# A change to a kernel

A Trainium2 kernel in raw Bass. Each change is traced through the code before it is run; then its result is given, and at the end why.

## The inputs

From the reference program:

~~~python
kernel_name = 'mk_sandwich_d1_jaxref_r4_401f01'
_drawn_inputs = setup_inputs
def setup_inputs(seed: int=0):
    np.random.seed(seed)
    _w = jnp.asarray
    def _L0_attn_setup():
        import jax, jax.numpy as jnp
        import numpy as np
        EMBED_DIM = 256
        NUM_HEADS = 16
        HEAD_DIM = EMBED_DIM // NUM_HEADS
        BATCH = 2
        SEQ = 512
        key = jax.random.key(seed)
        ks = jax.random.split(key, 9)
        f16 = jnp.float16
        def w(k):
            return (jax.random.normal(k, (EMBED_DIM, EMBED_DIM), dtype=jnp.float32) * 0.02).astype(f16)
        def b(k):
            return (jax.random.normal(k, (EMBED_DIM,), dtype=jnp.float32) * 0.02).astype(f16)
        hidden = (jax.random.normal(ks[0], (BATCH, SEQ, EMBED_DIM), dtype=jnp.float32) * 0.5).astype(f16)
        return {'hidden_states': hidden, 'wq': w(ks[1]), 'bq': b(ks[2]), 'wk': w(ks[3]), 'bk': b(ks[4]), 'wv': w(ks[5]), 'bv': b(ks[6]), 'wo': w(ks[7]), 'bo': b(ks[8])}
    _L0_attn_in = _L0_attn_setup()
    def _L0_ffn_setup():
        import jax, jax.numpy as jnp
        import numpy as np
        D, F, E, K = (256, 688, 8, 2)
        key = jax.random.key(seed)
        k0, k1, k2, k3, k4 = jax.random.split(key, 5)
        s = 0.02
        x = jax.random.normal(k0, (2, 128, D), jnp.float32)
        Ws = jax.random.normal(k1, (D, E), jnp.float32) * s
        bs = jnp.zeros((E,), jnp.float32)
        Wg = jax.random.normal(k2, (E, D, F), jnp.float32) * s
        Wu = jax.random.normal(k3, (E, D, F), jnp.float32) * s
        Wd = jax.random.normal(k4, (E, F, D), jnp.float32) * s
        return {'x': x, 'Ws': Ws, 'bs': bs, 'Wg': Wg, 'Wu': Wu, 'Wd': Wd}
    _L0_ffn_in = _L0_ffn_setup()
    _d = {'L0_attn_hidden_states': _L0_attn_in['hidden_states'], 'L0_attn_wq': _L0_attn_in['wq'], 'L0_attn_bq': _L0_attn_in['bq'], 'L0_attn_wk': _L0_attn_in['wk'], 'L0_attn_bk': _L0_attn_in['bk'], 'L0_attn_wv': _L0_attn_in['wv'], 'L0_attn_bv': _L0_attn_in['bv'], 'L0_attn_wo': _L0_attn_in['wo'], 'L0_attn_bo': _L0_attn_in['bo'], 'L0_ffn_Ws': _L0_ffn_in['Ws'], 'L0_ffn_bs': _L0_ffn_in['bs'], 'L0_ffn_Wg': _L0_ffn_in['Wg'], 'L0_ffn_Wu': _L0_ffn_in['Wu'], 'L0_ffn_Wd': _L0_ffn_in['Wd']}
    _x0 = _d['L0_attn_hidden_states']
    _d['L0_attn_hidden_states'] = jax.random.normal(jax.random.fold_in(jax.random.key(seed), 1), (8, 512, 256), dtype=_x0.dtype)
    del _x0
    return _d
def setup_inputs(seed=0):
    import zlib
    import numpy as np
    out = dict(_drawn_inputs(seed))
    spreads = {'L0_ffn_bs': (0.0, 0.1)}
    factors = {}
    for name, (base, spread) in spreads.items():
        noise = np.random.default_rng([zlib.crc32(name.encode()), seed]).standard_normal(out[name].shape)
        drawn = base * np.exp(spread * noise) if base else spread * noise
        out[name] = jnp.asarray(drawn.astype(out[name].dtype))
    for name, factor in factors.items():
        out[name] = (out[name] * factor).astype(out[name].dtype)
    return out
~~~

## The kernel

This version passes the check below. Parts that the changes do not touch are left out, as marked.

~~~python
from contextlib import ExitStack
import concourse.bass as bass
from concourse import mybir
ALU = mybir.AluOpType
ACT = mybir.ActivationFunctionType
AX = mybir.AxisListType
F32 = mybir.dt.float32
F16 = mybir.dt.float16
BF16 = mybir.dt.bfloat16
U32 = mybir.dt.uint32
P = 128
B, T, D = 8, 512, 256
H, HD = 16, 16
KD = D // P
QT = T // P
G, J = 4, 4
NT = B * QT
E, F = 8, 688
FC = -(-F // P)
FR = F - (FC - 1) * P
TILES_OF = ((0,), (1, 3), (2,))
FILLS = [(j, tiles) for tiles in TILES_OF for j in range(J)]
S_FILLS = [((j + J // 2) % J, tiles) for tiles in ((2, 0), (1,), (3,)) for j in range(J)]
CUTS = len(TILES_OF)
NF = len(FILLS)
def width(key_tiles):
    return sum(T - P * kt for kt in key_tiles)
P_COL = {(kt, j): sum(width(tiles) for _, tiles in FILLS[:i]) + width(tiles[:m])
         for i, (j, tiles) in enumerate(FILLS) for m, kt in enumerate(tiles)}
P_COLS = sum(width(tiles) for _, tiles in FILLS)
TOP = 2
TS = 2 * P
REGION = B * T + TS
TILES = (TOP * B * T + E * (TS - 1)) // TS
SPARE_TILES = TILES - TOP * B * T // TS
ROWS = E * REGION + (SPARE_TILES + 1) * TS
RESULTS = B * T + (E + SPARE_TILES + 1) * TS
W = D + 4
FIRST_TILE = 4 * G + 2
# ... lines 40 to 45 stand in the diff
GU_UP = (FC - 1) * P
GU_LAST = 2 * GU_UP
GU = GU_LAST + P // 2 + FR
UP_ROWS = GU - GU_LAST
PV_LAG = 7
LN_EPS = 1e-5
LN_EPS16 = 2.0 ** -24 * 168
# ... lines 53 to 61 left out
        self.eng, self.sem, self.spare, self.base, self.n = eng, sem, spare, 0, 0
# ... lines 63 to 73 left out
def build(nc, x, wq, wk, wv, wo, bq, bk, bv, bo, ws, bs, wg, wu, wd, out):
# ... lines 75 to 78 left out
    with outer:
        def sb(stack, name, shape, dt):
            return stack.enter_context(nc.sbuf_tensor(name, shape, dt))
        def sem(name):
            return outer.enter_context(nc.semaphore(name))
        spare = sem("spare")
        bank = [outer.enter_context(nc.psum_tensor(f"bank{i}", [P, 512], F32)) for i in range(8)]
        keep = {
            "ident": sb(outer, "ident", [P, P], F16),
            "gu": [sb(outer, f"gu_part{i}", [P, E * KD * GU], F16) for i in range(2)],
            "wd": [sb(outer, f"wd_part{i}", [P, E * FC * D], F16) for i in range(2)],
            "slot": sb(outer, "slot", [P, QT, TOP], U32),
            "rows": sb(outer, "rows", [P, QT, TOP, W // 2], F32),
# ... lines 92 to 102 left out
        attention(nc, sb, sem, spare, bank, keep, x, wq, wk, wv, wo, bq, bk, bv, bo, ws, bs, wg, wu, wd,
# ... lines 104 to 113 left out
def scatter_rows(gp, keep, xs_dram, part, parts):
    n = TOP * QT
    for i in range(part * n // parts, (part + 1) * n // parts):
# ... lines 117 to 121 left out
def attention(nc, sb, sem, spare, bank, keep, x, wq, wk, wv, wo, bq, bk, bv, bo, ws, bs, wg, wu, wd,
# ... lines 123 to 127 left out
    with stack:
# ... lines 129 to 142 left out
        mask = sb(stack, "mask", [P, T], F16)
        before = sb(stack, "before", [P, P], F16)
# ... lines 145 to 147 left out
        tile_xT = [sb(stack, f"tile_xT{j}", [P, KD, TS], F16) for j in range(2)]
# ... lines 149 to 171 left out
        xnT = sb(stack, "xnT", [P, KD, T], F16)
        qT = sb(stack, "qT", [P, G, T], F16)
        kT = sb(stack, "kT", [P, G, T], F16)
        va = sb(stack, "va", [P, G, QT, J, HD + 1], F16)
        v16 = sb(stack, "v16", [P, QT, J * HD], F16)
        nmax = sb(stack, "nmax", [P, 2, QT, P], F16)
        pT = sb(stack, "pT", [P, P_COLS], F16)
        gap_y = qT[:, 0:2, :].rearrange("p g t -> p (g t)").bitcast(F32).rearrange("p (t d) -> p t d", d=D)
# ... lines 180 to 191 left out
        unused = sb(stack, "unused", [P, 2, T], F16)
        rden = sb(stack, "rden", [P, QT, J], F32)
        att = sb(stack, "att", [P, QT, D], F16)
        attT = sb(stack, "attT", [P, KD, T], F16)
# ... lines 196 to 205 left out
        h1, h2 = [stage[1][:, :].bitcast(F16)[:, part * FC * D:(part + 1) * FC * D].rearrange("p (c n) -> p c n", c=CP)
                  for part in range(2)]
# ... lines 208 to 215 left out
        den = sb(stack, "den", [P, QT], F32)
        wts = sb(stack, "wts", [P, QT, TOP], F32)
        row = sb(stack, "row", [P, QT, E], F32)
        prow = [sb(stack, f"prow{r}", [P, QT, E], F32) for r in range(TOP)]
        slotf = sb(stack, "slotf", [P, QT, TOP], F32)
        rows16 = keep["rows"][:, :, :, :].bitcast(F16)
# ... lines 222 to 227 stand in the diff
        M16, C16 = M_BANK[:, :].bitcast(F16), C_BANK[:, :].bitcast(F16)
        TILE_XT16 = PV_BANK[:, 0:KD * TS // 2].bitcast(F16)
        spares = pT[:, 0:(SPARE_TILES + 1) * (TS // P) * W].rearrange("p (e t w) -> p e t w", t=TS // P, w=W)
        OUT = PV_BANK[:, :].rearrange("p (t j c) -> p t j c", t=QT, j=J)
        LOGITS_OF = [bank_[:, 0:QT * E].rearrange("p (t e) -> p t e", t=QT) for bank_ in (K_BANK, C_BANK)]
        RANKS_OF = [bank_[:, 64:64 + QT * E].rearrange("p (t e) -> p t e", t=QT) for bank_ in (K_BANK, C_BANK)]
# ... lines 234 to 277 left out
        s_mm = sem("s_mm")
        s_max = sem("s_max")
        st_mm = sem("st_mm")
# ... lines 281 to 288 left out
        e1_ready = sem("e1_ready")
        slot_ready = sem("slot_ready")
        cut_ready = sem("cut_ready")
        ids_ready = sem("ids_ready")
        spare_ready = sem("spare_ready")
        copy_ready = sem("copy_ready")
        zeros_out = sem("zeros_out")
# ... lines 296 to 301 stand in the diff
        lo_ready = sem("lo_ready")
        LAST = G * B - 1
        EARLY_AT = ({"q": (1, 2), "k": (3, 4), "v": (5,), "max": (6, 7), "attT": (7, 8), "xnT": (10, 11)},
                    {"q": (1, 2), "k": (3, 4), "v": (5,), "max": (6, 7), "y0": (0,), "y1": (2,)},
                    {"q": (1, 2), "k": (3, 4), "v": (5,), "max": (6, 7), "xn2T": (11,)},
                    {"q": (1, 2), "k": (3, 4), "v": (5,), "max": (6, 7), "logits": (1,), "ranks": (8,)})
        TILE_AT = ({"q": (1,), "k": (3,), "v": (5,), "max": (7,), "attT": (9,), "xnT": (11,)},
# ... lines 309 to 316 left out
        def evicted_at(grp, what):
            if grp >= FIRST_TILE:
                at = grp * NF + steps(grp, what)[-1]
                return at + 1 if what == "v" else at
            return grp * NF + {"q": 3, "k": 5, "v": 7, "max": 8, "attT": 9, "xnT": 11, "y0": 1, "y1": 3, "xn2T": 12}[what]
# ... lines 322 to 338 left out
        FIRST_PLAN = 3
        NB = CP + 1
        def gap_block(m, n):
            gate_bank, up_bank = S_BANK[(CP * m + min(n, CP - 1)) % 2], ST_BANK[(CP * m + min(n, CP - 1)) % 2]
            if n < CP - 1:
                return slice(0, P), n, slice(0, 2 * TS), gate_bank[:, :], up_bank[:, :]
            if n == CP - 1:
                return slice(0, P), n, slice(0, TS), gate_bank[:, 0:TS], gate_bank[:, TS:2 * TS]
            both = up_bank[:, 0:TS]
            return slice(0, FR), CP - 1, slice(TS, 2 * TS), both[0:FR, :], both[P // 2:P // 2 + FR, :]
# ... lines 349 to 353 left out
        AT_NEXT_NORM = ((0, 0), (0, 1), (0, 1), (0, 5), (0, 6))
# ... lines 355 to 362 left out
        def uses_of():
            use, count = {}, [0, 0, 0]
            def add(what, of, home):
                use[what, of] = (home, count[home])
# ... lines 367 to 372 left out
            for grp in range(G * B):
                for i in range(NF):
# ... lines 375 to 377 left out
            early = tuple(count)
# ... lines 379 to 387 left out
        def wait_taken(eng, key):
            home, n = USE[key]
            eng.wait_ge(TAKEN[home], n + 1)
        def filled(key):
            return FILLED[USE[key][0]]
        def taken(key):
            return TAKEN[USE[key][0]]
        def misc(key):
# ... lines 396 to 403 stand in the diff
                return stage[n % 2][:, :]
            return stage[n % 2][:, 0:KD * F]
        def landed(n):
            return sum(16 * (4 if m % 3 == 1 else 1) for m in range(n % 2, n + 1, 2))
        def places(n, part):
            e, which = n // 3, n % 3
            if which == 1:
                return ((keep["wd"][part][:, e * (FC * D):(e + 1) * (FC * D)], stage_of(n)),)
            dst = keep["gu"][part][:, e * (KD * GU):(e + 1) * (KD * GU)].rearrange("p (k c) -> p k c", k=KD)
# ... lines 413 to 416 left out
        with nc.Block() as block:
            @block.sync
            def _(sp):
                def load_x(dst, b, signal):
                    sp.dma_start(dst[:, :, :], x_v[b, :, :, :]).then_inc(signal, 16)
                def load_piece(n):
                    e, which, signal = n // 3, n % 3, piece_in[n % 2]
                    if n >= 2:
                        sp.wait_ge(lo_ready, n - 1)
                    if which == 1:
                        st = stage[n % 2]
                        sp.dma_start(st[:, 0:(FC - 1) * D].rearrange("p (c d) -> p c d", c=FC - 1),
                                     wd[e, 0:(FC - 1) * P, :].rearrange("(c p) d -> p c d", p=P)).then_inc(signal, 16)
                        for at, rows in ((0, FR), (FR, P // 2 - FR), (P // 2, FR)):
                            sp.dma_start(st[at:at + rows, (FC - 1) * D:FC * D],
                                         wd[e, (FC - 1) * P:(FC - 1) * P + rows, :]).then_inc(signal, 16)
                    else:
                        sp.dma_start(stage_of(n).rearrange("p (k f) -> p k f", k=KD),
                                     (wg, None, wu)[which][e, :, :].rearrange("(k p) f -> p k f", p=P)
                                     ).then_inc(signal, 16)
# ... lines 437 to 444 left out
                    row = sp.value_load(table[0:1, 0, n:n + 1], min_val=0, max_val=ROWS - TS)
                    sp.dma_start(xin[:, :, :], xs_dram[bass.ds(row, TS), :].rearrange("(t p) d -> p t d", p=P)
                                 ).then_inc(tile_in, 16)
                def tile_behind(grp):
                    n = grp + 2 - FIRST_TILE
                    if 0 <= n < EARLY_TILES:
                        load_tile(n)
# ... lines 452 to 464 stand in the diff
                        sp.wait_ge(x1_ready, b)
                        sp.dma_start(x1_v[b - 1, :, :, :], x1[:, :, :]).then_inc(x1_out, 16)
                    load_x(xr_sb, b, xr_in)
                    tile_behind(G * b + 2)
                    tile_behind(G * b + 3)
                    pieces(4, 2 * G)
# ... lines 471 to 484 left out
                load_piece(0)
                sp.wait_ge(zero_ready, 1)
                load_piece(1)
# ... lines 488 to 492 left out
                for n in range(2, EARLY + 2):
                    load_piece(n)
# ... lines 495 to 517 left out
            def _(pool):
# ... lines 519 to 525 left out
                ch.link(gp.iota(spare_ids[:, :, :], [[TS, SPARE_TILES + 1], [1, TS // P]],
                                base=B * T + E * TS, channel_multiplier=TS // P, **any_f))
# ... lines 528 to 538 left out
                for part in keep["gu"]:
                    ch.link(gp.memset(part[:, :].rearrange("p (r c) -> p r c", c=GU)[:, :, GU_LAST + FR:GU_LAST + P // 2],
# ... lines 541 to 548 left out
                diagonal = mask[:, T - P:T]
# ... lines 550 to 569 left out
                def cut(grp, c):
                    pool.wait_ge(p_ready, NF * grp + J * (c + 1) + 2)
                    tiles = TILES_OF[c]
                    at = P_COL[tiles[0], 0]
                    banks = pT[:, at:at + J * width(tiles)].rearrange("p (j n) -> p j n", j=J)
                    for kt in tiles:
                        at = P_COL[kt, 0] - P_COL[tiles[0], 0]
                        diagonal = banks[:, :, at:at + P]
                        last = gp.affine_select(out=diagonal, in_=diagonal, compare_op=ALU.is_ge, fill=0.0, base=0,
                                                pattern=[[0, J], [1, P]], channel_multiplier=-1)
# ... lines 580 to 588 left out
                def tile_low(n, m):
                    pool.wait_ge(h1_ready, 4 * n + m + 1)
                    cols = slice(0, 2 * TS) if m < CP - 1 else slice(0, TS)
# ... lines 592 to 605 left out
                def batch(b):
                    first, in_last, scattering = b == 0, b == B - 1, b >= 2
                    for g in range(G):
                        for c in range(CUTS):
                            at = (g, c)
                            if at == (0, 0) and not in_last:
                                rsqrt(1 if first else 3 * b - 1)
# ... lines 613 to 620 left out
                            if at == (1, 1) and not first:
                                rsqrt(3 * b - (1 if in_last else 0))
                            if at == (2, 0) and not first:
                                rsqrt(3 * b + 1 - (1 if in_last else 0))
                            if c < len(PIECES_AT[b, g]):
                                low_part(PIECES_AT[b, g][c])
# ... lines 627 to 632 left out
                for n in range(EARLY):
# ... lines 634 to 654 left out
                gp.iota(pad_ids, [[TS, E], [1, TS // P]], base=B * T, channel_multiplier=TS // P, **any_f
# ... lines 656 to 668 left out
            def _(act):
# ... lines 670 to 676 left out
                def evict(what, of):
                    key = (what, of)
                    if what == "y0" and of:
                        act.wait_ge(x1_out, 16 * of + 16)
                        act.wait_ge(xn2_ready, of)
# ... lines 682 to 686 left out
                    elif what == "q":
                        last = sc.activation(qT[:, of % G, :], misc(key)[:, :], ACT.Identity,
                                             bias=bq_sb[:, of % G:of % G + 1])
                    elif what == "k":
                        last = sc.activation(kT[:, of % G, :], misc(key)[:, :], ACT.Identity,
                                             bias=bk_sb[:, of % G:of % G + 1])
                    elif what == "v":
                        if of:
                            act.wait_ge(v_out, of)
                        last = sc.activation(v16[:, :, :].rearrange("p t c -> p (t c)"), misc(key)[:, 0:QT * J * HD], ACT.Copy)
                    elif what == "max":
                        last = sc.activation(qT[:, of % G, :], misc(key)[:, :], ACT.Copy)
                    else:
                        half = int(what[1])
# ... lines 701 to 707 stand in the diff
                    last.then_inc(hi_ready, 1)
                def scale_stage(n):
                    act.wait_ge(hi_ready, n + 1)
                    sc.activation(stage_of(n), stage_of(n), ACT.Copy, scale=WSCALE).then_inc(scaled_ready, 1)
                def copy_rows(b):
                    act.wait_ge(xn2_ready, b + 1)
                    sc.activation(rows16[:, :, 1, 0:D], xn2, ACT.Copy).then_inc(copy_ready, 1)
                def take_tile_xT(n):
# ... lines 716 to 720 left out
                    sc.activation(tile_xT[n % 2][:, :, :], TILE_XT16.rearrange("p (k t) -> p k t", k=KD), ACT.Copy
                                  ).then_inc(tile_xT_out, 1)
                def tanh(n, c):
                    rows, cols = slice(0, P if c < FC - 1 else FR), slice(TS * (c % 2), TS * (c % 2) + TS)
                    act.wait_ge(up_mm, FC * n + c + 1)
                    if n == 0 and c == 0:
                        act.wait_ge(lo_ready, PIECES)
# ... lines 728 to 733 left out
                def tile_high(n, part):
                    if n == 0 and part == 0:
                        act.wait_ge(rows_cleared, 1)
                    act.wait_ge(hid_ready, FC * n + (2, 4, 5, 6)[part])
                    if n:
                        act.wait_ge(down_mm, CP * (n - 1) + min(part, CP - 1) + 1)
                    rows, m, cols = ((slice(0, P), 0, slice(0, 2 * TS)), (slice(0, P), 1, slice(0, 2 * TS)),
                                     (slice(0, P), 2, slice(0, TS)), (slice(0, FR), 2, slice(TS, 2 * TS)))[part]
# ... lines 742 to 761 left out
                def batch(b, first, in_last):
                    for g in range(G):
                        grp = G * b + g
                        for i, (j, tiles) in enumerate(FILLS):
                            lo, hi = P_COL[tiles[0], j], P_COL[tiles[0], j] + width(tiles)
                            act.wait_ge(st_mm, NF * grp + i + 1)
                            act.wait_ge(pv_mm, NF * grp + i + 1)
                            sc.activation(pT[:, lo:hi], ST_BANK[i % 2][:, 0:hi - lo], ACT.Exp,
                                          scale=1.0 / INV_SCALE).then_inc(p_ready, 1)
                            n = grp - FIRST_TILE
                            if n >= 1 and i == 0:
                                tile_high(n - 1, 3)
                            if n >= 0 and i in (4, 8, 10):
                                tile_high(n, (4, 8, 10).index(i))
                            if n >= 0 and i in AT_UP:
# ... lines 777 to 782 stand in the diff
                                take_tile_xT(n + 1)
                            if (g, i) == (3, 2) and not first:
                                copy_rows(b - 1)
                            if (g, i) == (3, 5) and not first:
                                weight(b - 1)
                            if i in (3, 7) and i // 4 < len(PIECES_AT[b, g]):
                                high_part(PIECES_AT[b, g][i // 4])
                            if i in (4, 8) and i // 4 <= len(PIECES_AT[b, g]):
                                scale_stage(PIECES_AT[b, g][i // 4 - 1])
                evict("xnT", 0)
                for g in range(G - 1):
# ... lines 794 to 799 stand in the diff
                evict("max", 0)
                for n in range(2, EARLY):
                    high_part(n)
                    scale_stage(n)
                act.wait_ge(zeros_out, 16)
                for b in range(B):
                    batch(b, b == 0, b == B - 1)
# ... lines 807 to 849 left out
            def _(dve):
# ... lines 851 to 860 left out
                v.memset(nmax[:, 1, :, :], 0.0).then_inc(pv_mm, NF)
# ... lines 862 to 880 left out
                def bias_v(grp):
# ... lines 882 to 884 left out
                    bias = bv_sb[:, 64 * g:64 * (g + 1)].rearrange("p (j d) -> p j d", j=J)
                    v.tensor_tensor(va[:, g, :, :, 0:HD], v16[:, :, :].rearrange("p t (j d) -> p t j d", j=J),
                                    bias.unsqueeze(1).broadcast_to([P, QT, J, HD]), ALU.add).then_inc(v_out, 1)
                def maxima(grp, g, i):
                    j, tiles = S_FILLS[i]
                    at = 0
                    dve.wait_ge(s_mm, NF * grp + i + 1)
                    for qt in tiles:
                        n = P * (qt + 1)
                        last = v.tensor_tensor_reduce(
                            out=unused[:, i % 2, at:at + n], in0=S_BANK[i % 2][:, at:at + n], in1=mask[:, T - n:T],
                            scale=-1.0, scalar=3.0e38, op0=ALU.add, op1=ALU.min,
                            accum_out=nmax[:, g % 2, qt, 32 * j + HD:32 * j + HD + 1])
                        at += n
                    last.then_inc(s_max, 1)
                def take_att(grp, g):
                    dve.wait_ge(pv_mm, NF * (grp + 2))
                    o = PV_BANK[:, :].rearrange("p (t j c) -> p t j c", t=QT, j=J)
                    ch.link(v.reciprocal(rden[:, :, :], o[:, :, :, HD]))
                    v.tensor_tensor(att[:, :, 64 * g:64 * (g + 1)].rearrange("p t (j d) -> p t j d", j=J), o[:, :, :, 0:HD],
                                    rden[:, :, :].unsqueeze(3).broadcast_to([P, QT, J, HD]), ALU.mult).then_inc(att_out, 1)
# ... lines 906 to 973 left out
                def slots(b, at):
# ... lines 975 to 994 left out
                    elif at == 3:
                        ch.settle()
                        v.tensor_copy(slot[:, :, :], slotf[:, :, :])
                        v.tensor_copy(keep["rows"][:, :, :, :].bitcast(U32)[:, :, :, D // 2], ids[:, :, :])
                        v.tensor_copy(keep["rows"][:, :, :, D // 2 + 1], wts[:, :, :]
                                      ).then_inc(slot_ready, 1)
                        ch.mark(v.tensor_scalar(ids[:, :, :], ids[:, :, :], float(T), None, ALU.add))
                def next_norm(b, n, at, first=False):
                    if at in (0, 1):
                        if at == 0:
                            dve.wait_ge(x_in, 16 * b + 16)
                        norm_stats(x_sb, at)
                    elif at == 2:
                        norm_moments(n)
                    elif at in (3, 4):
                        if at == 3 and not first:
                            wait_filled(dve, ("xnT", b - 1))
                        last = norm_scale(xn, x_sb, n, at - 3)
                        if at == 4:
                            last.then_inc(xn_ready, 1)
# ... lines 1015 to 1047 left out
                def gate(n, c):
                    rows, cols = slice(0, P if c < FC - 1 else FR), slice(TS * (c % 2), TS * (c % 2) + TS)
# ... lines 1050 to 1052 left out
                def product(n, c):
                    rows, cols = slice(0, P if c < FC - 1 else FR), slice(TS * (c % 2), TS * (c % 2) + TS)
# ... lines 1055 to 1058 left out
                def tile_last_low(n):
                    dve.wait_ge(h1_ready, 4 * n + 4)
                    cols = slice(TS, 2 * TS)
                    v.tensor_tensor(h1[P // 2:P // 2 + FR, CP - 1, cols], hid[0:FR, CP - 1, cols],
                                    h1[0:FR, CP - 1, cols], ALU.subtract).then_inc(low_ready, 1)
                def batch(b, first, in_last):
                    for g in range(G):
# ... lines 1066 to 1068 left out
                            wait_filled(dve, ("max", grp))
                        n = grp - FIRST_TILE
                        for i in range(NF):
                            if n >= 0 and i % 2:
                                gate(n, i // 2)
                                product(n, i // 2)
                            if ahead:
# ... lines 1076 to 1082 stand in the diff
                                if g == 1 and not first:
                                    wait_filled(dve, ("attT", b - 1))
                                take_att(grp - 1, (g - 1) % G)
                            for k, at in enumerate(AT_NEXT_NORM):
                                if at == (g, i) and not in_last:
                                    next_norm(b + 1, 1 if first else 3 * b - 1, k)
                            for k, at in enumerate(AT_FINISH):
                                if at == (g, i) and not first:
                                    finish(b - 1, 3 * b - (1 if in_last else 0), k)
                            for k, at in enumerate(AT_PLAN):
                                if at == (g, i) and b >= FIRST_PLAN:
                                    plan(b - FIRST_PLAN, k)
                            for k, at in enumerate(AT_ROUTE):
                                if at == (g, i) and not first:
                                    route(b - 1, k)
                            for k, at in enumerate(AT_SLOTS):
                                if at == (g, i) and not first:
                                    slots(b - 1, k)
# ... lines 1101 to 1107 stand in the diff
                dve.wait_ge(const_ready, 1)
                for g in range(G - 1):
                    bias_v(g)
                dve.wait_ge(pv_mm, NF)
                for i in range(NF):
                    maxima(0, 0, i)
                for i in range(NF):
# ... lines 1115 to 1123 left out
                for at in range(len(AT_PLAN)):
                    plan(B - FIRST_PLAN, at)
# ... lines 1126 to 1192 left out
            def _(pe):
                mm = nc.tensor.matmul
# ... lines 1195 to 1198 left out
                def transpose4(key, src, halves):
# ... lines 1200 to 1202 left out
                    for k in halves:
                        for t in range(QT):
                            last = nc.tensor.transpose(target[:, T * k + P * t:T * k + P * (t + 1)],
# ... lines 1206 to 1208 left out
                def project(key, weights, halves):
                    if 0 in halves:
                        wait_free(key)
                    for k in halves:
                        last = mm(misc(key)[:, :], weights[:, k, key[1] % G, :], xnT[:, k, :],
                                  start=(k == 0), stop=(k == KD - 1))
                    if KD - 1 in halves:
                        last.then_inc(filled(key), 1)
                def project_v(grp):
                    key, g = ("v", grp), grp % G
                    wait_free(key)
                    for t in range(QT):
                        for k in range(KD):
# ... lines 1222 to 1241 stand in the diff
                    g = grp % G
                    if half == 0:
                        pe.wait_ge(s_max, NF * (grp + 1))
                        wait_free(("max", grp))
                        mm(Q_BANK[:, :], ident[:, :], qT[:, g, :], start=True, stop=False)
                    else:
                        for t in range(QT):
                            last = mm(Q_BANK[:, P * t:P * (t + 1)], nmax[:, g % 2, t, :], ident[:, :],
                                      start=False, stop=(t == QT - 1))
                        last.then_inc(q_filled, 1)
                def values(grp, i):
                    g = grp % G
                    j, tiles = FILLS[i]
# ... lines 1255 to 1258 left out
                    if j == 0:
                        pe.wait_ge(cut_ready, CUTS * grp + i // J + 1)
                    for kt in tiles:
                        for qt in range(kt, QT):
                            at = P_COL[kt, j] + P * (qt - kt)
                            last = mm(OUT[:, qt, j, 0:HD + 1], pT[:, at:at + P], va[:, g, kt, j, :],
                                      start=(i == 0 and qt == 0), stop=(i == NF - 1 and qt == QT - 1))
                    last.then_inc(pv_mm, 1)
                def project_out(b, half):
# ... lines 1268 to 1270 left out
                    for t in (2 * half, 2 * half + 1):
                        for k in range(KD):
                            last = mm(misc(key)[:, D * (t % 2):D * (t % 2 + 1)], attT[:, k, P * t:P * (t + 1)],
                                      wo_sb[:, k, :], start=(k == 0), stop=(k == KD - 1))
                    last.then_inc(filled(key), 1)
                def logits(b):
# ... lines 1277 to 1279 left out
                    for t in range(QT):
                        for s in range(3 * KD):
                            last = mm(LOGITS_OF[1 - USE[key][0]][:, t, :], attT[:, s // 3, P * t:P * (t + 1)],
                                      ws_part[:, s // 3, s % 3, :], start=(s == 0), stop=(s == 3 * KD - 1))
                    last.then_inc(filled(key), 1)
                def ranks(b):
# ... lines 1286 to 1288 left out
                    for t in range(QT):
                        for s in range(t + 1):
                            mm(RANKS_OF[1 - USE[key][0]][:, t, :], (before if s == t else ones)[:, :], both[:, s, :],
                               start=(s == 0), stop=(s == t))
                    for s in range(QT):
                        last = mm(TOTAL_OF[1 - USE[key][0]], ones[:, :], both[:, s, :], start=(s == 0), stop=(s == QT - 1))
# ... lines 1295 to 1304 left out
                def tile_up(n, c, col):
# ... lines 1306 to 1315 left out
                    for target, at, width_ in sources:
                        for s in range(2 * KD):
                            k, part = s // 2, s % 2
                            last = mm(target, keep["gu"][part][:, bass.ds(col + (k * GU + at), width_)],
                                      tile_xT[n % 2][:, k, :], start=(s == 0), stop=(s == 2 * KD - 1))
                    last.then_inc(up_mm, 1)
                def tile_down(n, c, col):
# ... lines 1323 to 1328 left out
                    for s, (h, rows, w) in enumerate(products):
# ... lines 1330 to 1333 left out
                        for t in range(TS // P):
                            at = (c % 2) * TS + t * P
                            last = mm(Y_BANK[:, D * t:D * (t + 1)], h[0:rows, c // 2, at:at + P],
                                      keep["wd"][w][0:rows, bass.ds(col + c * D, D)],
# ... lines 1338 to 1345 left out
                def batch(b, first, in_last):
                    for g in range(G):
                        grp = G * b + g
                        ahead, n = grp + 2 <= LAST, grp - FIRST_TILE
                        if n >= 0:
                            before_, expert[0] = expert[0], expert_of(n)
                        wait_taken(pe, ("max", grp))
# ... lines 1353 to 1364 stand in the diff
                            for m in VALUES_AT.get(i, ()):
                                if m == 0 and -1 <= n:
                                    pe.wait_ge(tile_xT_out, n + 2)
                                values(grp, m)
                            for what in NAMES:
                                of, at = subject(grp, what), steps(grp, what)
                                if of is None or i not in at:
                                    continue
                                halves = range(KD) if len(at) == 1 else (at.index(i),)
                                if what in ("q", "k"):
                                    if of % G == 0:
                                        wait_taken(pe, ("xnT", of // G))
                                    project((what, of), wq_sb if what == "q" else wk_sb, halves)
                                elif what == "v":
                                    project_v(of)
                                elif what == "max":
                                    for half in halves:
                                        add_maxima(of, half)
                                elif what == "attT":
                                    pe.wait_ge(att_out, G * b)
                                    transpose4((what, of), att, halves)
                                elif what == "xnT":
                                    pe.wait_ge(xn_ready, of + 1)
                                    transpose4((what, of), xn, halves)
                                elif what in ("y0", "y1"):
                                    project_out(of, int(what[1]))
                                elif what == "xn2T":
                                    pe.wait_ge(xn2_ready, of + 1)
                                    transpose4((what, of), xn2, halves)
                                elif what == "logits":
                                    logits(of)
                                else:
                                    ranks(of)
                            if -1 <= n and i == AT_TILE_T:
                                tile_transpose(n + 1)
                            if n >= 0 and i in AT_UP:
                                tile_up(n, AT_UP[i], expert[0] * (KD * GU))
                            if n >= 0 and i in AT_DOWN:
                                tile_down(n, AT_DOWN[i], expert[0] * (FC * D))
                            if n >= 1 and i in AT_LATE_DOWN:
                                tile_down(n - 1, AT_LATE_DOWN[i], before_ * (FC * D))
                pe.wait_ge(const_ready, 1)
                pe.wait_ge(xn_ready, 1)
                transpose4(("xnT", 0), xn, range(KD))
# ... lines 1409 to 1415 stand in the diff
                            pe.wait_ge(s_max, n - 1)
                        scores_qk(grp, i)
                for g in range(G - 1):
                    project(("q", g), wq_sb, range(KD))
                    project(("k", g), wk_sb, range(KD))
                    project_v(g)
                wait_taken(pe, ("q", G - 2))
# ... lines 1423 to 1428 left out
                for i in range(NF):
# ... lines 1430 to 1433 left out
                def gap_ups(m, c, col):
# ... lines 1435 to 1439 left out
                    elif k == 0:
                        pe.wait_ge(s_max, NF * G * B)
                        pe.wait_ge(p_ready, NF * G * B + 2)
                    gate_bank, up_bank = S_BANK[k % 2], ST_BANK[k % 2]
                    last = None
                    for half in range(2):
                        n, cols = 2 * c + half, slice(TS * half, TS * (half + 1))
# ... lines 1447 to 1454 left out
                        for target, at, width_ in sources:
                            for s in range(2 * KD):
                                kd, part = s // 2, s % 2
                                last = mm(target, keep["gu"][part][:, bass.ds(col + (kd * GU + at), width_)],
                                          tile_xT[(WOVEN + m) % 2][:, kd, :], start=(s == 0), stop=(s == 2 * KD - 1))
                    last.then_inc(gap_up, 1)
                def gap_downs(m, col):
                    pe.wait_ge(tile_y_ready, WOVEN + m)
                    for c in range(FC):
# ... lines 1464 to 1468 left out
                        for s, (h, rows, w) in enumerate(products):
# ... lines 1470 to 1473 left out
                            for t in range(TS // P):
                                at = (c % 2) * TS + t * P
                                last = mm(Y_BANK[:, D * t:D * (t + 1)], h[0:rows, c // 2, at:at + P],
                                          keep["wd"][w][0:rows, bass.ds(col + c * D, D)],
# ... lines 1478 to 1481 left out
                for m in range(GAP):
                    now = following
                    gap_ups(m, 0, now * (KD * GU))
# ... lines 1485 to 1490 left out
                    gap_ups(m, 1, now * (KD * GU))
                    if m == 4:
                        ranks(B - 1)
                    gap_ups(m, 2, now * (KD * GU))
# ... lines 1495 to 1504 left out
def experts(nc, sb, sem, spare, bank, keep, x1_all, x1_in, x1_dram, xs_dram, ys_dram, out):
# ... lines 1506 to 1511 left out
    PAIR = 2
    ys_v = ys_dram[0:B * T, :].rearrange("(i t p) d -> i p t d", t=TT, p=P)
    out_v = out.rearrange("b (h t p) d -> (b h) p t d", t=TT, p=P)
    ident, gu_part, wd_part = keep["ident"], keep["gu"], keep["wd"]
    stack = ExitStack()
    with stack:
# ... lines 1518 to 1561 left out
        def block_of(n):
            if n < CP - 1:
                return slice(0, P), n, slice(0, 2 * TS), G_BANK[n][:, :], U_BANK[n][:, :]
            c = CP - 1
            if n == c:
                return slice(0, P), c, slice(0, TS), G_BANK[c][:, 0:TS], G_BANK[c][:, TS:2 * TS]
            both = U_BANK[c][:, 0:TS]
            return slice(0, FR), c, slice(TS, 2 * TS), both[0:FR, :], both[P // 2:P // 2 + FR, :]
# ... lines 1570 to 1572 left out
        with nc.Block() as block:
# ... lines 1574 to 1597 left out
            def _(pool):
# ... lines 1599 to 1609 left out
                def store(h, j, first=False):
                    hold(pool, y_ready, 2 * h + j + 2, spare)
                    if not first:
# ... lines 1613 to 1633 left out
            def _(act):
# ... lines 1635 to 1668 left out
                def root(m):
                    lo = PAIR * m
                    act.wait_ge(var_ready, lo + PAIR)
                    sc.activation(std[:, lo:lo + PAIR, :], mv[:, lo:lo + PAIR, :, 1], ACT.Sqrt, bias=eps[:, 0:1]
# ... lines 1673 to 1686 left out
            def _(dve):
# ... lines 1688 to 1690 left out
                def tile(h, j, first):
                    i = 2 * h + j
                    dve.wait_ge(xin_in[j], 16 * h + 16)
                    if not first:
# ... lines 1695 to 1738 left out
                def inverse(m):
                    lo = PAIR * m
                    dve.wait_ge(std_ready, m + 1)
                    v.reciprocal(rstd[:, lo:lo + PAIR, :], std[:, lo:lo + PAIR, :]).then_inc(inverse_ready, 1)
                def offset(m):
                    lo = PAIR * m
                    dve.wait_ge(inverse_ready, m + 1)
                    v.scalar_tensor_tensor(shift[:, lo:lo + PAIR, :], mv[:, lo:lo + PAIR, :, 0], -1.0,
                                           rstd[:, lo:lo + PAIR, :], ALU.mult, ALU.mult).then_inc(shift_ready, 1)
# ... lines 1748 to 1759 left out
            def _(pe):
                mm = nc.tensor.matmul
# ... lines 1762 to 1768 left out
                def up(i, j, c, col):
                    last = None
                    for half in range(2):
                        n, cols = 2 * c + half, slice(TS * half, TS * (half + 1))
# ... lines 1773 to 1778 left out
                        else:
                            sources = ((U_BANK[c][:, 0:TS], GU_LAST, GU - GU_LAST),)
                        for dst, at, width in sources:
                            for s in range(2 * KD):
                                k, part = s // 2, s % 2
                                last = mm(dst[0:width, :], gu_part[part][:, bass.ds(col + (k * GU + at), width)],
# ... lines 1785 to 1788 left out
                def down(i, col, is_last):
                    following = None
                    for c in range(FC):
# ... lines 1792 to 1799 left out
                        for s, (h, rows, w) in enumerate(full if c < FC - 1 else last_chunk):
                            for t in range(TT):
# ... lines 1802 to 1806 left out
                                last = mm(Y_BANK[t][:, 0:D], h[0:rows, c // 2, at:at + P],
# ... lines 1808 to 1811 left out
                def tile(h, j, is_last, expert):
                    i = 2 * h + j
                    col_gu, col_d = expert * (KD * GU), expert * (FC * D)
# ... lines 1815 to 1833 left out
_OUT = ("out_0", (B, T, D), "float32")
def kernel(**inputs):
# ... lines 1836 to 1839 left out
    def by_head(w):
        w = w.T.reshape(KD, P, G, J, HD)
        r = np.zeros((KD, P, G, J, 32), w.dtype)
        r[..., :HD] = w
        return np.ascontiguousarray(r.reshape(KD, P, G, P).transpose(1, 0, 2, 3))
    def bias_by_head(b, fill):
        r = np.zeros((G, J, 32), b.dtype)
        r[..., :HD] = b.reshape(G, J, HD)
        r[..., HD] = fill
        return np.ascontiguousarray(r.reshape(G, P).T)
    def by_slice(w):
        return np.ascontiguousarray(w.T.reshape(KD, P, D).transpose(1, 0, 2))
    arrays = {
# ... lines 1853 to 1858 left out
        "wg": a["L0_ffn_Wg"], "wu": a["L0_ffn_Wu"], "wd": a["L0_ffn_Wd"],
# ... lines 1860 to 1867 left out
~~~

## The check

Each version is built for the chip and then run in the instruction-level simulator with its race detector on. The run must end, and the outputs must be finite and agree with the reference within bounds. A version can fail by a data race, a semaphore race, a deadlock, NaN or inf, wrong values, a read of memory that it has not written, or a refusal by the build. The simulator fills memory that was never written with NaN and refuses most reads of bytes that still belong to an earlier tile.

## Change 1, to the kernel above

~~~diff
--- before.py
+++ after.py
@@ -40,6 +40,7 @@
 M_MAX = B * T // TS
 WOVEN = G * B - FIRST_TILE
 GAP = 7
+HOT = 16
 EARLY_TILES = WOVEN + GAP
 LATER_TILES = TILES - EARLY_TILES
 CP = FC // 2
@@ -222,6 +223,12 @@
         slot, xn2 = keep["slot"], rows16[:, :, 0, 0:D]
         ids = sb(stack, "ids", [P, QT, TOP], F32)
         spare_ids = sb(stack, "spare_ids", [P, SPARE_TILES + 1, TS // P], F32)
+        last_gu = [part[:, (E - 1) * KD * GU:E * KD * GU].rearrange("p (k c) -> p k c", k=KD) for part in keep["gu"]]
+        last_wd = [part[:, (E - 1) * FC * D:E * FC * D] for part in keep["wd"]]
+        alone = [part[:, k, T * m:T * (m + 1)] for part in last_gu for k in range(KD) for m in range(2)]
+        alone += [part[:, T * m:T * (m + 1)] for part in last_wd for m in range(FC * D // T)]
+        alone += [part[:, :, :].rearrange("p k t -> p (k t)") for part in tile_xT]
+        k_alone = [alone[J * g:J * (g + 1)] for g in range(G)]
         S_BANK, ST_BANK = (bank[0], bank[1]), (bank[2], bank[3])
         PV_BANK, Q_BANK, K_BANK, M_BANK = bank[4], bank[5], bank[6], bank[7]
         X_BANK, Y_BANK, C_BANK = K_BANK, M_BANK, Q_BANK
@@ -296,6 +303,8 @@
         dve_chain = sem("dve_chain")
         ws_chain = sem("ws_chain")
         y16_ready = sem("y16_ready")
+        alone_zero = sem("alone_zero")
+        alone_in = [sem(f"alone_in{g}") for g in range(G)]
         piece_in = [sem(f"piece_in{j}") for j in range(2)]
         hi_ready = sem("hi_ready")
         scaled_ready = sem("scaled_ready")
@@ -396,8 +405,10 @@
             return MISC[USE[key][0]]
         PIECES = 3 * E
         EARLY = 6
-        PIECES_AT = {(b, g): tuple(range(EARLY + 2 * (G * b + g), min(EARLY + 2 * (G * b + g) + 2, PIECES)))
+        HELD = 3 * (E - 1)
+        PIECES_AT = {(b, g): tuple(range(EARLY + 2 * (G * b + g), min(EARLY + 2 * (G * b + g) + 2, HELD)))
                      for b in range(B) for g in range(G)}
+        PIECES_AT[HOT // G, 0], PIECES_AT[HOT // G, 1] = (HELD, HELD + 1), (HELD + 2,)
         def stage_of(n):
             which = n % 3
             if which == 1:
@@ -452,13 +463,15 @@
                 def batch(b):
                     first = EARLY + 2 + 2 * G * b
                     def pieces(lo, hi):
-                        for n in range(first + lo, min(first + hi, PIECES)):
+                        for n in range(first + lo, min(first + hi, HELD + 2)):
                             load_piece(n)
                     pieces(0, 2)
                     tile_behind(G * b)
                     if b < B - 2:
                         sp.wait_ge(xn_ready, b + 2)
                         load_x(x_sb, b + 2, x_in)
+                    if b == HOT // G:
+                        load_piece(HELD + 2)
                     pieces(2, 4)
                     tile_behind(G * b + 1)
                     if b:
@@ -701,7 +714,16 @@
                         last = sc.activation(y[:, 2 * half:2 * half + 2, :],
                                              misc(key)[:, :].rearrange("p (t d) -> p t d", t=2), ACT.Copy)
                     last.then_inc(taken(key), 1)
+                def spread_k(of):
+                    wait_taken(act, ("k", of))
+                    act.wait_ge(alone_zero, 1)
+                    for j in range(J):
+                        act.dma_start(k_alone[of % G][j][32 * j:32 * j + 32, :], kT[32 * j:32 * j + 32, of % G, :]
+                                      ).then_inc(alone_in[of % G], 16)
                 def high_part(n):
+                    if n == HELD:
+                        act.wait_ge(st_mm, NF * HOT)
+                        act.wait_ge(s_mm, NF * (HOT + 2))
                     act.wait_ge(piece_in[n % 2], landed(n))
                     for dst, src in places(n, 0):
                         last = sc.activation(dst, src, ACT.Copy, scale=WSCALE)
@@ -777,6 +799,8 @@
                                 tanh(n, AT_UP[i])
                             for what, of in EVICT_AT.get(NF * grp + i, ()):
                                 evict(what, of)
+                            if i == 6 and grp + 3 < HOT + 2:
+                                spread_k(grp + 3)
                             if n >= 1 and i == 5:
                                 take_tile_y(n - 1)
                             if -1 <= n and i == AT_TILE_T:
@@ -794,6 +818,7 @@
                     evict("q", g)
                     evict("k", g)
                     evict("v", g)
+                    spread_k(g)
                 for n in range(2):
                     high_part(n)
                     scale_stage(n)
@@ -1076,7 +1101,7 @@
                                 maxima(grp + 2, (g + 2) % G, i)
                             if n >= 1 and i == 1:
                                 tile_last_low(n - 1)
-                            if (b, g, i) == (FIRST_PLAN, 0, 7):
+                            if (grp, i) == (HOT + 1, 11):
                                 dve.wait_ge(lo_ready, PIECES)
                                 v.memset(h1[P // 4:P // 2, CP - 1, TS:2 * TS], 0.0).then_inc(rows_cleared, 1)
                             if i == AT_TAKE_ATT and not (first and g == 0):
@@ -1101,7 +1126,12 @@
                             for what, of in EVICT_AT.get(NF * grp + i - 1, ()):
                                 if what == "v":
                                     bias_v(of)
-                for at in range(len(AT_NEXT_NORM)):
+                for at in range(3):
+                    next_norm(0, 0, at, first=True)
+                for n, rows in enumerate(alone):
+                    last = v.memset(rows, 0.0)
+                last.then_inc(alone_zero, 1)
+                for at in range(3, len(AT_NEXT_NORM)):
                     next_norm(0, 0, at, first=True)
                 dve.wait_ge(bias_ready, 2)
                 dve.wait_ge(w_in, 16 * 10)
@@ -1222,20 +1252,26 @@
                             last = mm(misc(key)[:, 64 * t:64 * (t + 1)], xnT[:, k, P * t:P * (t + 1)],
                                       wv_sb[:, k, 64 * g:64 * (g + 1)], start=(k == 0), stop=(k == KD - 1))
                     last.then_inc(filled(key), 1)
-                def scores_qk(g, i):
-                    (j, tiles), at = S_FILLS[i], 0
+                def scores_qk(grp, i):
+                    (j, tiles), at, g = S_FILLS[i], 0, grp % G
+                    spread = grp < HOT + 2
+                    rows = slice(0, P) if spread else slice(32 * j, 32 * j + 32)
+                    keys = k_alone[g][j] if spread else kT[:, g, :]
                     for qt in tiles:
                         n = P * (qt + 1)
-                        last = mm(S_BANK[i % 2][:, at:at + n], qT[32 * j:32 * j + 32, g, P * qt:P * (qt + 1)],
-                                  kT[32 * j:32 * j + 32, g, 0:n], start=True, stop=True)
+                        last = mm(S_BANK[i % 2][:, at:at + n], qT[rows, g, P * qt:P * (qt + 1)],
+                                  keys[rows, 0:n], start=True, stop=True)
                         at += n
                     last.then_inc(s_mm, 1)
-                def scores_kq(g, i):
-                    (j, tiles), at = FILLS[i], 0
+                def scores_kq(grp, i):
+                    (j, tiles), at, g = FILLS[i], 0, grp % G
+                    spread = grp < HOT
+                    rows = slice(0, P) if spread else slice(32 * j, 32 * j + 32)
+                    keys = k_alone[g][j] if spread else kT[:, g, :]
                     for kt in tiles:
                         n = T - P * kt
-                        last = mm(ST_BANK[i % 2][:, at:at + n], kT[32 * j:32 * j + 32, g, P * kt:P * (kt + 1)],
-                                  qT[32 * j:32 * j + 32, g, P * kt:T], start=True, stop=True)
+                        last = mm(ST_BANK[i % 2][:, at:at + n], keys[rows, P * kt:P * (kt + 1)],
+                                  qT[rows, g, P * kt:T], start=True, stop=True)
                         at += n
                     last.then_inc(st_mm, 1)
                 def add_maxima(grp, half):
@@ -1353,12 +1389,14 @@
                         if ahead:
                             wait_taken(pe, ("q", grp + 2))
                             wait_taken(pe, ("k", grp + 2))
+                            if grp + 2 < HOT + 2:
+                                pe.wait_ge(alone_in[(grp + 2) % G], 16 * J * ((grp + 2) // G + 1))
                         for i in range(NF):
                             pe.wait_ge(p_ready, NF * grp + i + 1)
-                            scores_kq(g, i)
+                            scores_kq(grp, i)
                             if ahead:
                                 pe.wait_ge(s_max, NF * (grp + 2) + i - 1)
-                                scores_qk((g + 2) % G, i)
+                                scores_qk(grp + 2, i)
                             if grp:
                                 for m in LATE_AT.get(i, ()):
                                     values(grp - 1, m)
@@ -1409,7 +1447,7 @@
                 pe.wait_ge(w_in, 16 * 10)
                 wait_taken(pe, ("xnT", 0))
                 def first_scores(grp):
-                    wait_taken(pe, ("k", grp))
+                    pe.wait_ge(alone_in[grp], 16 * J)
                     for i in range(NF):
                         n = NF * grp + i
                         if n >= 2:
~~~

### Trace

**1. The diff, hunk by hunk.**
- `HOT = 16`: a group threshold.
- `last_gu`, `last_wd`, `alone`, `k_alone`: views over expert 7's slices of `keep["gu"]` and `keep["wd"]`, and over `tile_xT`.
- Semaphores `alone_zero` and `alone_in[0..3]`.
- `HELD` = 21: `PIECES_AT` stops at piece 20 and puts 21, 22 at group 16 and 23 at group 17.
- SP: `pieces` stops at 22; `load_piece(23)` is issued in batch 4.
- ACT: `spread_k` issues four DMAs from `kT`; `high_part(21)` gains two waits; calls at i == 6 and in the prologue.
- DVE: the `rows_cleared` memset moves from (3, 0, 7) to group 17, i = 11; sixteen memsets are added.
- PE: both score functions take the group number and contract over 128 rows when `spread`; new waits on `alone_in`.

**2. Shapes.** FC = 6, FR = 48, GU = 640·2 + 64 + 48 = 1392. Each gu part gives 2 k × 2 m = 4 views of 512 columns, reaching column 1024 of 1392; two parts give 8. FC·D = 1536 gives 3 views per wd part, so 6. Each `tile_xT` is 2·256 = 512 columns, so 2. The total is 16 = G·J. The views are F16 like `kT`, and a DMA moves [32, 512] to [32, 512] with no cast. From ACT that is legal. No SBUF is added.

**3. Are the other rows zero, not NaN?** PE reads all 128 rows of `k_alone[g][j]`, while the DMA writes only rows 32j to 32j+31. The DVE loop memsets all sixteen views over 128 partitions and its last one increments `alone_zero`; `spread_k` waits for it. The Trainium skill's PSUM page calls the VectorE queue strict FIFO, so the last memset stands for the earlier ones. Pool's gu memset touches columns 1328 to 1343 only, outside 0:1024. The prologue's weight pieces 0 to 5 belong to experts 0 and 1. The other operand, `qT`, is written on all 128 rows by `evict("q")`, with finite padding, so its products with zeros are zero.

**4. Arithmetic.** `k_alone[g][j]` holds head j's 32 rows, its row HD included, where `kT` had them. The sum over 128 rows equals the old 32-row sum. In `scores_kq` the other heads' maxima rows in `qT` also meet zeros. The result is unchanged.

**5. Prologue.** ACT runs evict q, k, v, then `spread_k(g)` for g = 0, 1, 2. DVE's memsets stand before `next_norm` steps 3 and 4 and need nothing from ACT, so `alone_zero` comes before `xn_ready`. `first_scores(grp)` now waits for `alone_in[grp]` at 64 in place of k taken. Does q lose its order? `wait_taken(pe, ("q", G - 2))` is still printed after the projections, and the DMA follows ACT's own wait on k, which follows q. Group 2 waits at group 0 for 64·(2//4+1) = 64, which `spread_k(2)` supplies.

**6. Middle trip, group 5.** At i = 6 ACT calls `spread_k(8)` after k was evicted at step 5 of the same stream. The slot is 0, last held by group 4. Its readers are `scores_qk(4)` in group 2 and `scores_kq(4)` in group 4; ACT has waited for st_mm 12·5+7, so both are complete. PE at the start of group 6 waits for `alone_in[0]` at 64·(8//4+1) = 192, from groups 0, 4 and 8. Each set of four is fully awaited before the next set on that semaphore is issued, so increments of two rounds cannot mix.

**7. Does a DMA still read `kT` when it is rewritten?** `kT[:, 0]` is rewritten with k of group 12 during group 9. PE waited for the DMA at group 6, and ACT in group 9 waited on st_mm from PE. That chain closes it.

**8. Last trips.** The condition `grp + 3 < 18` ends at group 14, which spreads 17. PE waits for 17 at group 15. Group 16's `scores_kq` reads `kT` slot 0, holding group 16, not rewritten before group 17. `scores_qk(18)` reads slot 2, guarded by `wait_taken(pe, ("k", 18))`. The change from full-array to row-tile matmuls on a bank is separated by the p_ready and s_max waits.

**9. Expert 7's bytes.** `high_part(21)` runs at group 16, i = 3, and waits for st_mm 192 and s_mm 216: all spread readers, groups 0 to 15 and 0 to 17. PE has passed both before group 16, so the wait is satisfiable. Pieces 22 and 23 follow on ACT. Pool's wait in `low_part` is left out; it consumes the scaled stage, which follows `high_part`. `take_tile_xT(0)` runs in group 17, after group 15's last reads of those bytes.

**10. Counts of pieces.** Groups 0 to 6 take two each, 6 to 19; group 7 takes 20; groups 8 to 15 take none. A length of 1 makes i = 7 and i = 8 skip, and an empty tuple skips all. Groups 16 and 17 take 21, 22 and 23, so `hi_ready` stays sequential. SP loads 8 to 15, then 16 to 22, and 23 in batch 4. Load 22 waits for lo_ready 21, given in group 7.

**11. Can `load_piece(23)` block?** It needs lo_ready 22, from piece 21 in group 16. Before it on SP stand `load_tile(0)` and xn_ready 6, which DVE gives in group 16, i = 6. Lines 437 to 444 of `load_tile` are left out; a wait there on all pieces would close a cycle, but none is printed. ACT needs piece 23 at group 17, i = 3, after everything named.

**12. Stage aliases.** `h1` and `h2` lie in stage[1], used by piece 23. The moved memset waits for `lo_ready` PIECES in group 17, i = 11; ACT scales piece 23 at i = 4 and Pool takes it at cut 0, so DVE's step i = 11 is not in that path. `tanh(0, 0)` keeps its lo_ready wait, and `tile_high(0, 0)` waits for `rows_cleared` in group 18. Whether another buffer aliases a stage before group 18 is not printed.

**13. PE's first read of expert 7.** It may come early in group 18. The waits of `tile_up` are left out. `values(17, 4)` waits for cut_ready 53, and cut (17, 1) comes after `low_part(23)` in Pool's order. That wait likely falls in group 17.

**14. Weighing.** The riskiest new access is ACT's and Pool's write of expert 7's weights over the spread keys, closed by `act.wait_ge(s_mm, NF * (HOT + 2))` with its st_mm partner. The residual risk is a left-out wait or stage alias around tile 0, which would show as a deadlock or a race. No printed line leads to a failure, so the forecast is a pass.

Verdict before the run: it passes the check (chance of passing: 82 in 100).

### Result

The version passed the check. It also gave the right result on a Trainium2 chip.

## Why change 1 passed

A near version failed with a semaphore race:

~~~text
SemaphoreRace: PE (I-7176) waits for semaphore $175 alone_in >= 64, which can be met by Activation (I-1812) (incremented it to 16), Activation (I-1813) (incremented it to 32), Activation (I-1814) (incremented it to 48), Activation (I-1815) (incremented it to 64) and also by Activation (I-1825) (incremented it to 80), Activation (I-1826) (incremented it to 96), Activation (I-1827) (incremented it to 112), Activation (I-1828) (incremented it to 128): on hardware the wait may pass after either.
~~~

From that version to this one:

~~~diff
--- before.py
+++ after.py
@@ -305,5 +305,5 @@
         y16_ready = sem("y16_ready")
         alone_zero = sem("alone_zero")
-        alone_in = sem("alone_in")
+        alone_in = [sem(f"alone_in{g}") for g in range(G)]
         piece_in = [sem(f"piece_in{j}") for j in range(2)]
         hi_ready = sem("hi_ready")
@@ -720,5 +720,5 @@
                     for j in range(J):
                         act.dma_start(k_alone[of % G][j][32 * j:32 * j + 32, :], kT[32 * j:32 * j + 32, of % G, :]
-                                      ).then_inc(alone_in, 16)
+                                      ).then_inc(alone_in[of % G], 16)
                 def high_part(n):
                     if n == HELD:
@@ -1391,5 +1391,5 @@
                             wait_taken(pe, ("k", grp + 2))
                             if grp + 2 < HOT + 2:
-                                pe.wait_ge(alone_in, 16 * J * (grp + 3))
+                                pe.wait_ge(alone_in[(grp + 2) % G], 16 * J * ((grp + 2) // G + 1))
                         for i in range(NF):
                             pe.wait_ge(p_ready, NF * grp + i + 1)
@@ -1448,5 +1448,5 @@
                 wait_taken(pe, ("xnT", 0))
                 def first_scores(grp):
-                    pe.wait_ge(alone_in, 16 * J * (grp + 1))
+                    pe.wait_ge(alone_in[grp], 16 * J)
                     for i in range(NF):
                         n = NF * grp + i
~~~

The easiest place to break is the prologue. ACT calls `spread_k(g)` for groups 0, 1 and 2, each issuing four DMAs with increments of 16, and nothing makes PE consume group 0, or group 0's DMAs complete, before group 1 is issued. The line that keeps this right is `.then_inc(alone_in[of % G], 16)`: groups 0, 1 and 2 each count on their own semaphore, so 64 on `alone_in[0]` can come only from group 0's four DMAs.

The near version had one `alone_in`. Its message shows a PE wait for 64 that I-1812 to I-1815 can meet, but so can I-1825 to I-1828. Likely these are the sets of groups 0 and 1 and the wait is `first_scores(0)`. The rule is in the message and in the skill's DMA page: DMAs complete out of order, and two in flight on one semaphore can fill each other's count. PE could then read zeroed or half-filled key rows.

Reuse is ordered too. `spread_k(4)` is issued in group 1 at i = 6, after ACT's `st_mm` wait, while PE passed the 64 on `alone_in[0]` in `first_scores(0)`. The later wait is `16 * J * ((grp + 2) // G + 1)`: 128 for group 4, 192 for group 8. The zeros in the other rows come before the DMAs through `act.wait_ge(alone_zero, 1)`.

The trace in hindsight. The forecast was right. Step 6 decided it: "Each set of four is fully awaited before the next set on that semaphore is issued", which holds for all four semaphores. Step 5 checked the prologue's values, but did not say that sharing one semaphore across groups 0, 1 and 2 would be the danger.

Recounted: 16 views, waits of 192 and 216, 53 for `cut_ready`, pieces 16 to 22, last spread 17 in group 14.

Steps 9, 11, 12 and 13 rested partly on left-out lines: the wait in `low_part`, the waits in `load_tile`, other stage aliases and the waits of `tile_up`; step 13 also inferred the place of `values(17, 4)`. The pass settles these doubts for the check, and the separate chip run gave the right result.

To carry over. When a change issues several sets of DMAs before the first is awaited, check that no later set increments the semaphore on which an earlier set is awaited, unless it is ordered after the earlier set's increments. Where a semaphore is reused, find the chain that places the old wait, or the increments it counted, before the new issue.
